# A change to a kernel

A Trainium2 kernel in raw Bass. Each change is traced through the code before it is run; then its result is given, and at the end why.

## The inputs

The reference program's inputs, by name, type and shape:

~~~text
L0_attn_a_x: float32 [8, 512, 128]
L0_attn_a_Wq: float32 [128, 128]
L0_attn_a_bq: float32 [128]
L0_attn_a_Wk: float32 [128, 128]
L0_attn_a_bk: float32 [128]
L0_attn_a_Wv: float32 [128, 128]
L0_attn_a_bv: float32 [128]
L0_attn_a_Wo: float32 [128, 128]
L0_attn_a_bo: float32 [128]
L0_attn_a_alpha: float32 [16, 5]
L0_attn_a_phi: float32 [16, 5]
L0_attn_a_temperature: float32 [1]
L0_attn_a_gamma: float32 [128]
L0_attn_a_beta: float32 [128]
L0_attn_b_Wq: float32 [128, 128]
L0_attn_b_bq: float32 [128]
L0_attn_b_Wk: float32 [128, 128]
L0_attn_b_bk: float32 [128]
L0_attn_b_Wv: float32 [128, 128]
L0_attn_b_bv: float32 [128]
L0_attn_b_dist_emb: float32 [511, 8]
L0_ffn_W_router: float32 [128, 8]
L0_ffn_W_up: float32 [8, 128, 512]
L0_ffn_W_down: float32 [8, 512, 128]
L0_ffn_W_sh_up: float32 [128, 512]
L0_ffn_W_sh_down: float32 [512, 128]
~~~

## The kernel

This version passes the check below. Parts that the changes do not touch are left out, as marked.

~~~python
from contextlib import ExitStack
import numpy as np
import concourse.bass as bass
from concourse import mybir
F32 = mybir.dt.float32
BF16 = mybir.dt.bfloat16
I32 = mybir.dt.int32
U32 = mybir.dt.uint32
ALU = mybir.AluOpType
ACT = mybir.ActivationFunctionType
AX = mybir.AxisListType
P = 128
B, L, D = 8, 512, 128
H, HD = 16, 8
QT = L // P
NT = B * QT
HG = 4
NG = B * H // HG
GPB = H // HG
VW = HD + 1
FREQS = (31.0, 37.0, 41.0, 43.0, 47.0)
NF = len(FREQS)
# ... lines 23 to 27 left out
TILES = 72
MAX_POS = 256
FAR = 120.0
ACT_LAST = (0,)
LEFT = "hhhmml"
RIGHT = "mhlhmh"
# ... lines 34 to 39 stand in the diff
SHARP = 2.0 * float(np.sqrt(HD))
def build(nc, a):
    ctx = ExitStack()
    with ctx:
        dram = {
            n: nc.dram_tensor(n, (B * H, NR, L), BF16, kind="Internal").ap()
            for n in ("qa_parts", "ka_parts", "qb_parts", "kb_parts")
        }
        dram["xn"] = nc.dram_tensor("xn", (NT * P, D), F32, kind="Internal").ap()
        dram["ys"] = nc.dram_tensor("ys", (TILES * P, D), F32, kind="Internal").ap()
        dram["t_parts"] = nc.dram_tensor("t_parts", (NR, 2, WIN), BF16, kind="Internal").ap()
        dram["v_b"] = nc.dram_tensor("v_b", (B, P, GPB * QT * HG * VW), F32, kind="Internal").ap()
        def sb(c, name, shape, dt=F32):
            return c.enter_context(nc.sbuf_tensor(name, shape, dt))
        def ps(c, name, shape, dt=F32):
            return c.enter_context(nc.psum_tensor(name, shape, dt))
        held = []
        def sem(c, name):
            held.append(nc.alloc_semaphore(name=name))
            return held[-1]
# ... lines 60 to 63 left out
        dram["wave_out"] = nc.dram_tensor("wave_out", (NG + 1, P, L), F32, kind="Internal").ap()
        ident = sb(ctx, "ident", [P, P])
        mv = sb(ctx, "mv", [P, NT, 2])
        rstd = sb(ctx, "rstd", [P, NT])
        with ExitStack() as c:
            V = sb(c, "V", [P, NG + 1, QT, HG, VW])
            params = sb(c, "params", [P, GPB, 3, HG * NF])
            bound = sb(c, "bound", [P, 1])
            with ExitStack() as c2:
                X = sb(c2, "X", [P, NT, D])
                project_block(nc, sb, ps, sem, "a", a, X, V, ident, mv, rstd, dram, params, bound)
            wave_attention(nc, sb, ps, sem, a, V, ident, dram, params, bound)
        X = sb(ctx, "X2", [P, NT, D])
        wave_output(nc, sb, ps, sem, a, X, ident, mv, rstd, dram)
# ... lines 78 to 88 stand in the diff
        block = c.enter_context(nc.Block())
        @block.sync
        def _(sp):
            sp.dma_start(a["out"].rearrange("b (t p) d -> p (b t) d", p=P), X[:]).then_inc(stored, 16)
            sp.wait_ge(stored, 16)
def layer_norm(nc, sb, sem, name, src, mv, rstd):
    with ExitStack() as c:
# ... lines 96 to 105 left out
        block = c.enter_context(nc.Block())
        @block.vector
        def _(dve):
            for t in range(NT):
                dve.bn_stats(stats[:, t, :], src[:, t, :]).then_inc(stat, 1)
            for t in range(NT):
                dve.wait_ge(stat, t + 1)
                dve.bn_aggr(mv[:, t, :], stats[:, t, :]).then_inc(aggr, 1)
            dve.wait_ge(aggr, NT)
            dve.tensor_scalar(var[:], mv[:, :, 1], 1e-5, None, ALU.add).then_inc(var_ready, 1)
            dve.wait_ge(root_ready, 1)
            dve.reciprocal(t1[:], root[:]).then_inc(step, 1)
            dve.wait_ge(step, 1)
            dve.tensor_tensor(t2[:], t1[:], t1[:], ALU.mult).then_inc(step, 1)
            dve.wait_ge(step, 2)
            dve.scalar_tensor_tensor(out=t2[:], in0=t2[:], scalar=-0.5, in1=var[:],
                                     op0=ALU.mult, op1=ALU.mult).then_inc(step, 1)
            dve.wait_ge(step, 3)
            dve.tensor_scalar(t2[:], t2[:], 1.5, None, ALU.add).then_inc(step, 1)
            dve.wait_ge(step, 4)
            dve.tensor_tensor(rstd[:], t1[:], t2[:], ALU.mult).then_inc(step, 1)
        @block.scalar
# ... lines 128 to 134 stand in the diff
    NS = len(sides)
    SPLIT = (0, 2 * QT, NT)
    with ExitStack() as c:
        wq = sb(c, layer + "_wq", [P, D])
        wk = sb(c, layer + "_wk", [P, D])
        wv = sb(c, layer + "_wv", [P, D])
# ... lines 141 to 152 left out
        full = [sb(c, f"{layer}_full{s}", [P, 2, L]) for s in range(NS)]
        rest = [sb(c, f"{layer}_rest{s}", [P, 2, L]) for s in range(NS)]
        part = {(s, w): sb(c, f"{layer}_part{s}{w}", [P, 2, L], BF16) for s in range(NS) for w in "hml"}
# ... lines 156 to 158 left out
        raw = sb(c, layer + "_raw", [P, 2, H * NF])
        turns = sb(c, layer + "_turns", [P, H * NF])
# ... lines 161 to 172 left out
        x_loaded = [sem(c, f"{layer}_x_loaded{b}") for b in range(B)] if wave else []
# ... lines 174 to 195 left out
        stored = [[sem(c, f"{layer}_stored{s}{u}") for u in range(2)] for s in range(NS)]
# ... lines 197 to 199 left out
        t_loaded = sem(c, layer + "_t_loaded")
        t_step = sem(c, layer + "_t_step")
        t_stored = sem(c, layer + "_t_stored")
        block = c.enter_context(nc.Block())
        nload = 6 + (3 if wave else 0)
        each = 16 * len(PLACES[LEFT])
        @block.sync
        def _(sp):
            x = a["x"].rearrange("b (t p) d -> b p t d", p=P)
            def load_x(b):
                sp.dma_start(X[:, b * QT:(b + 1) * QT, :], x[b]).then_inc(x_loaded[b], 16)
            def send(b):
                u = b % 2
                for s, (_, dst, order) in enumerate(sides):
                    for w, first, step, count in PLACES[order]:
                        sp.wait_ge({"h": high, "m": mid, "l": low}[w], b * NS + s + 1)
                        sp.dma_start(
                            dram[dst][b * H:(b + 1) * H, :, :].rearrange("h (d r) n -> (h d) r n", d=HD)
                            [:, first:first + step * (count - 1) + 1:step, :],
                            part[s, w][:, u, :].rearrange("p (a n) -> p a n", a=1).to_broadcast((P, count, L))
                        ).then_inc(stored[s][u], 16)
                if not wave:
                    sp.wait_ge(v_taken, (b + 1) * QT)
                    sp.dma_start(dram["v_b"][b, :, :],
                                 Vs[:, u].rearrange("p g t h d -> p (g t h d)")).then_inc(v_stored[u], 16)
            if wave:
# ... lines 226 to 228 left out
                sp.dma_start(raw[:, 0, :], a["phi"].to_broadcast((P, H * NF))).then_inc(small, 16)
                sp.dma_start(raw[:, 1, :], a["alpha"].to_broadcast((P, H * NF))).then_inc(small, 16)
            for t, src in ((wq, "wq"), (wk, "wk"), (wv, "wv")):
                sp.dma_start(t[:], a[layer + "_" + src]).then_inc(small, 16)
            for t, src in ((bq, "bq"), (bk, "bk")):
                sp.dma_start(t[:], a[layer + "_" + src]).then_inc(small, 16)
            sp.dma_start(bv[:], a[layer + "_bv"].to_broadcast((P, D))).then_inc(small, 16)
            if wave:
                for b in range(2, B):
                    load_x(b)
# ... lines 239 to 246 stand in the diff
                        for w, first, step, count in PLACES[order]:
                            sp.dma_start(
                                dram["t_parts"][:, way, :].rearrange("(d r) n -> d r n", d=HD)
# ... lines 250 to 255 stand in the diff
                for s in range(NS):
                    sp.wait_ge(stored[s][u], each * (B // 2))
            if wave:
                sp.wait_ge(t_stored, 32 * len(PLACES[LEFT]))
        @block.vector
        def _(dve):
            def statistics(k):
                lo, hi = SPLIT[k], SPLIT[k + 1]
                some = slice(lo, hi)
                for t in range(lo, hi):
                    if wave and t % QT == 0:
                        dve.wait_ge(x_loaded[t // QT], 16)
                    dve.bn_stats(stats[:, t, :], X[:, t, :]).then_inc(stat, 1)
                for t in range(lo, hi):
                    dve.wait_ge(stat, t + 1)
                    dve.bn_aggr(mv[:, t, :], stats[:, t, :]).then_inc(aggr, 1)
                dve.wait_ge(aggr, hi)
                dve.tensor_scalar(var[:, some], mv[:, some, 1], 1e-5, None, ALU.add).then_inc(var_ready, 1)
# ... lines 274 to 283 left out
                dve.tensor_tensor(rstd[:, some], t1[:, some], t2[:, some], ALU.mult).then_inc(norm, 1)
# ... lines 285 to 301 left out
            def residues(b):
                u = b % 2
                for s in range(NS):
                    dve.wait_ge(high, b * NS + s + 1)
# ... lines 306 to 310 left out
            def lows(b):
                u = b % 2
                for s in range(NS):
                    dve.wait_ge(mid, b * NS + s + 1)
                    if b >= 2:
                        dve.wait_ge(stored[s][u], each * (b // 2))
                    dve.tensor_tensor(part[s, "l"][:, u, :], rest[s][:, u, :], part[s, "m"][:, u, :],
                                      ALU.subtract).then_inc(low, 1)
            if wave:
# ... lines 320 to 330 left out
                dve.memset(V[:, 0, :, :, :], 1.0).then_inc(ones_made, 1)
                dve.memset(V[:, 1:, :, :, HD:VW], 1.0).then_inc(ones_made, 1)
# ... lines 333 to 349 left out
            if wave:
                dve.wait_ge(topped, NS * B)
                dve.tensor_reduce(topr[:], top[:], AX.X, ALU.max).then_inc(topped, 1)
# ... lines 353 to 360 left out
                for w in range(2):
                    dve.tensor_copy(params[:, :, w, :],
                                    raw[:, w, :].rearrange("p (g n) -> p g n", g=GPB)).then_inc(prep, 1)
                phases = raw[:, 0, :].rearrange("p (h f) -> p h f", f=NF)
                for f in range(NF):
                    dve.scalar_tensor_tensor(
                        out=later[:].rearrange("p (h f) -> p h f", f=NF)[:, :, f], in0=phases[:, :, 0],
# ... lines 368 to 373 stand in the diff
                pool.memset(ident[:], 0.0).then_inc(made, 1)
                pool.memset(t_full[:], 0.0).then_inc(t_clear, 1)
                pool.wait_ge(made, 1)
                pool.affine_select(out=ident[:], in_=ident[:], compare_op=ALU.not_equal, fill=1.0,
                                   base=0, pattern=[[-1, P]], channel_multiplier=1).then_inc(ident_made, 1)
                pool.wait_ge(t_loaded, 32)
                pool.tensor_scalar(t_full[:], t_full[:], SHARP, None, ALU.mult).then_inc(t_step, 1)
                pool.wait_ge(t_step, 1)
                pool.tensor_copy(t_part["h"][:], t_full[:]).then_inc(t_step, 1)
                pool.wait_ge(t_step, 2)
                pool.tensor_tensor(t_rest[:], t_full[:], t_part["h"][:], ALU.subtract).then_inc(t_step, 1)
                pool.wait_ge(t_step, 3)
                pool.tensor_copy(t_part["m"][:], t_rest[:]).then_inc(t_step, 1)
                pool.wait_ge(t_step, 4)
                pool.tensor_tensor(t_rest[:], t_rest[:], t_part["m"][:], ALU.subtract).then_inc(t_step, 1)
                pool.wait_ge(t_step, 5)
                pool.tensor_copy(t_part["l"][:], t_rest[:]).then_inc(t_step, 1)
                pool.wait_ge(topped, NS * B + 1)
                pool.partition_all_reduce(topa[:], topr[:], P, bass.bass_isa.ReduceOp.max).then_inc(topped, 1)
                pool.wait_ge(topped, NS * B + 2)
                pool.tensor_tensor(bound[:], topa[:, 0:1], topa[:, 1:2], ALU.mult).then_inc(topped, 1)
        @block.scalar
        def _(act):
            def find_roots(k):
                some = slice(SPLIT[k], SPLIT[k + 1])
# ... lines 399 to 405 left out
            def take_side(b, s):
                u = b % 2
                if b >= 2:
                    act.wait_ge(residue, (b - 2) * NS + s + 1)
# ... lines 410 to 418 left out
                if b >= 2:
                    act.wait_ge(stored[s][u], each * (b // 2))
                act.copy(part[s, "h"][:, u, :], full[s][:, u, :]).then_inc(high, 1)
            def take_rest(b, s):
                act.wait_ge(residue, b * NS + s + 1)
# ... lines 424 to 426 left out
            act.wait_ge(prep, 5 if wave else 2)
# ... lines 428 to 437 left out
        def _(pe):
# ... lines 439 to 466 left out
def wave_attention(nc, sb, ps, sem, a, V, ident, dram, params, bound):
    N = QT * L
    HALF = N // 2
    SR, AR = 2, 2 * HG
# ... lines 471 to 474 left out
    with ExitStack() as c:
# ... lines 476 to 479 left out
        wave = sb(c, "wave", [P, 2, NF, N])
# ... lines 481 to 512 left out
        block = c.enter_context(nc.Block())
        def load(sp, g, u):
            for dst, src in ((qp, "qa_parts"), (kp, "ka_parts")):
                sp.dma_start(dst[:, u, :, :], dram[src][bass.ds(g * HG, HG), :, :]
                             .rearrange("h r n -> r h n")).then_inc(qk_loaded[u], 16)
        @block.sync
        def _(sp):
            for u in range(2):
                load(sp, u, u)
            def pair(gg, last):
                for u in range(2):
                    g = gg * 2 + u
                    sp.wait_ge(out_taken, g + 1 + C_TAKEN)
                    sp.dma_start(dram["wave_out"][bass.ds(g, 1), :, :].rearrange("g p n -> p (g n)"),
                                 og[:]).then_inc(out_stored, 16)
                    if not last:
                        sp.wait_ge(s_ps, (g + 1) * 2 * HG + C_SPS)
                        load(sp, g + 2, u)
            with sp.Fori(0, NG // 2 - 1) as gg:
                pair(gg, False)
            pair(NG // 2 - 1, True)
            sp.wait_ge(out_taken, NG + 1 + C_TAKEN)
            sp.dma_start(dram["wave_out"][NG, :, :], og[:]).then_inc(out_stored, 16)
            sp.wait_ge(out_stored, 16 * (NG + 1) + C_STORED)
        @block.gpsimd
        def _(pool):
            pool.tensor_copy(par[:, 0, :, :], params[:, 0, :, :]).then_inc(par_ready, 1)
# ... lines 540 to 561 left out
            pool.tensor_copy(Vg[:, 0, :, :, :], V[:, NG, :, :, :]).then_inc(v_ready, 1)
        @block.tensor
        def _(pe):
# ... lines 565 to 569 left out
            def make_scores(n, u, h, half):
                pe.wait_ge(s_ready, n * 2 + half + C_SREADY)
# ... lines 572 to 628 left out
        def _(act):
            def take_scores(n, u, h, ng, half, general):
                cols = slice(half * HALF, (half + 1) * HALF)
                act.wait_ge(s_ps, n * 2 + half + 1 + C_SPS)
# ... lines 633 to 696 left out
        def _(dve):
            def make_turns(n, u, h, f, general):
                at = wave[:, h % 2, f, :]
                src, scalar, row = first[:, h % SR, :], FREQS[0] / FREQS[f], 2
                if general:
                    per, src, row = 1.0 / FREQS[f], s[:, h % SR, :], 0
                    k = n * (3 * NF) + 3 * f
                    dve.tensor_scalar(at, src, per, ROUND, ALU.mult, ALU.add).then_inc(reduced, 1)
                    dve.wait_ge(reduced, k + 1)
                    dve.tensor_scalar(at, at, ROUND, None, ALU.subtract).then_inc(reduced, 1)
# ... lines 707 to 710 left out
                    src, scalar = at, float(2 ** FRAC)
                dve.tensor_scalar(angle[:, h % 2, f, :], src, scalar, par[:, u, row, h * NF + f:h * NF + f + 1],
                                  ALU.mult, ALU.add).then_inc(turned if f < NF - 1 else last_turned, 1)
            def make_angles(n, u, h, gs, general):
                dve.wait_ge(s_ready, gs + (h + 1) * 2 + C_SREADY)
                per_head = NF - 1 if general else NF - 2
                for f in range(NF + 1):
# ... lines 718 to 725 left out
                    if f:
                        at = angle[:, h % 2, f - 1, :]
                        if f == 1 and not general:
                            at = first[:, h % SR, :]
# ... lines 730 to 735 left out
            def add_sine(n, u, h, f):
                dve.wait_ge(sine, n * NF + f + 1 + C_SINE)
                for half in range(2):
                    cols = slice(half * HALF, (half + 1) * HALF)
                    if f == PE_F:
                        dve.wait_ge(summed, n * 2 + half + 1 + C_SUMMED)
                        other = psA[:, half * 2:half * 2 + 2, :].rearrange("p a n -> p (a n)")
                    else:
                        dve.wait_ge(added, n * ADDS + (f - PE_F - 1) * 2 + half + 1 + C_ADDED)
# ... lines 745 to 764 left out
            dve.tensor_scalar(far[:], bound[:], FAR * min(FREQS) / HD, None, ALU.is_ge).then_inc(far_ready, 1)
# ... lines 766 to 778 left out
def wave_output(nc, sb, ps, sem, a, X, ident, mv, rstd, dram):
    with ExitStack() as c:
        Y = sb(c, "Y", [P, NT, D])
        with ExitStack() as c2:
# ... lines 783 to 801 left out
            block = c2.enter_context(nc.Block())
            @block.sync
            def _(sp):
                sp.sem_inc(t_ps, 1)
                sp.sem_inc(y_ready, QT)
                sp.sem_inc(o_ready, 1)
                sp.sem_inc(g_ps, 2)
                sp.dma_start(wo[:], a["wo"]).then_inc(loaded, 16)
                sp.dma_start(bo[:], a["bo"].to_broadcast((P, D))).then_inc(loaded, 16)
                sp.dma_start(X[:], a["x"].rearrange("b (t p) d -> p (b t) d", p=P)).then_inc(loaded, 16)
                with sp.Fori(0, B // 2) as bb:
                    for u in range(2):
                        sp.wait_ge(g_ps, bb * 2 + u + 1)
                        sp.dma_start(o[:, u, :, :], dram["wave_out"][bass.ds((bb * 2 + u) * GPB + 1, GPB), :, :]
                                     .rearrange("g p n -> p g n")).then_inc(o_loaded[u], 16)
                sp.wait_ge(loaded, 48)
            @block.scalar
            def _(act):
                with act.Fori(0, B) as b:
                    act.wait_ge(t_ps, b + 2)
                    act.copy(oT[:], psT[:]).then_inc(t_ready, 1)
            @block.tensor
            def _(pe):
                pe.wait_ge(loaded, 48)
                with pe.Fori(0, B // 2) as bb:
                    for u in range(2):
                        b = bb * 2 + u
                        pe.wait_ge(o_loaded[u], bb * 16 + 16)
                        pe.wait_ge(o_ready, b + 1)
                        for qt in range(QT):
                            for g in range(GPB):
                                mm = pe.transpose(psG[:, qt, g, :, :].rearrange("p h n -> p (h n)"),
                                                  o[:, u, g, qt * P:(qt + 1) * P], ident[:])
                        mm.then_inc(g_ps, 1)
                        pe.wait_ge(o_ready, b + 2)
                        for qt in range(QT):
                            mm = pe.transpose(psT[:, qt * P:(qt + 1) * P], oq[:, qt, :], ident[:])
                        mm.then_inc(t_ps, 1)
                        pe.wait_ge(t_ready, b + 1)
                        pe.wait_ge(y_ready, b * QT + QT)
                        for qt in range(QT):
                            mm = pe.matmul(psY[:, qt, :], oT[:, qt * P:(qt + 1) * P], wo[:], start=True, stop=True)
                        mm.then_inc(y_ps, 1)
            @block.vector
            def _(dve):
                dve.wait_ge(loaded, 48)
                with dve.Fori(0, B) as b:
                    dve.wait_ge(g_ps, b + 3)
                    dve.tensor_scalar(orec[:, 0, :, :], psG[:, :, :, :, HD].rearrange("p q g h -> p q (g h)"),
                                      1e-10, None, ALU.add).then_inc(o_sum, 1)
                    dve.wait_ge(o_sum, b + 1)
                    dve.reciprocal(orec[:, 1, :, :], orec[:, 0, :, :]).then_inc(o_rec, 1)
                    dve.wait_ge(o_rec, b + 1)
                    dve.wait_ge(t_ps, b + 1)
                    dve.tensor_tensor(oq[:].rearrange("p q (h d) -> p q h d", h=H),
                                      psG[:, :, :, :, 0:HD].rearrange("p q g h d -> p q (g h) d"),
                                      orec[:, 1, :, :].rearrange("p q (h o) -> p q h o", o=1)
                                      .to_broadcast((P, QT, H, HD)), ALU.mult).then_inc(o_ready, 1)
                    dve.wait_ge(y_ps, b + 1)
                    for qt in range(QT):
                        dve.tensor_tensor(Y[:, bass.ds(b * QT + qt, 1), :].rearrange("p a n -> p (a n)"),
                                          psY[:, qt, :], bo[:], ALU.add).then_inc(y_ready, 1)
        layer_norm(nc, sb, sem, "lny", Y, mv, rstd)
        with ExitStack() as c2:
# ... lines 866 to 869 left out
            block = c2.enter_context(nc.Block())
            HALF_T = NT // 2
            @block.sync
            def _(sp):
                sp.dma_start(gamma[:], a["gamma"].to_broadcast((P, D))).then_inc(loaded, 16)
                sp.dma_start(beta[:], a["beta"].to_broadcast((P, D))).then_inc(loaded, 16)
                sp.wait_ge(loaded, 32)
            @block.vector
            def _(dve):
                for t in range(NT):
                    dve.tensor_scalar(Y[:, t, :], Y[:, t, :], mv[:, t, 0:1], rstd[:, t:t + 1],
                                      ALU.subtract, ALU.mult).then_inc(step, 1)
                dve.wait_ge(loaded, 32)
                dve.wait_ge(step, NT)
                wide = (P, NT, D)
                dve.tensor_tensor(Y[:], Y[:], gamma[:].rearrange("p (o d) -> p o d", o=1).to_broadcast(wide),
                                  ALU.mult).then_inc(step, 1)
                dve.tensor_tensor(X[:], X[:], beta[:].rearrange("p (o d) -> p o d", o=1).to_broadcast(wide),
                                  ALU.add).then_inc(step, 1)
                dve.wait_ge(step, NT + 2)
                dve.tensor_tensor(X[:], X[:], Y[:], ALU.add).then_inc(step, 1)
def experts(nc, sb, ps, sem, name, a, X, ident, mv, rstd, dram):
# ... lines 892 to 902 left out
    with ExitStack() as c:
# ... lines 904 to 936 left out
        rows = sb(c, name + "_rows", [P, NT, 2, P], BF16)
# ... lines 938 to 990 left out
        block = c.enter_context(nc.Block())
        @block.sync
        def _(sp):
            def store(g):
                sp.wait_ge(ys_ready, g + 1)
                sp.dma_start(y_d[g * GT * P:(g + 1) * GT * P, :].rearrange("(t p) d -> p t d", p=P),
                             ys[:, g % 2, :].rearrange("p (t d) -> p t d", d=D)).then_inc(ys_stored[g % 2], 16)
            sp.dma_start(wr[:], a["w_router"]).then_inc(wr_loaded, 16)
            sp.dma_start(su[:], a["w_sh_up"]).then_inc(shared_loaded, 16)
            sp.dma_start(sd[:], a["w_sh_down"]).then_inc(shared_loaded, 16)
            sp.dma_start(wu[:], a["w_up"]).then_inc(experts_loaded, 16)
            sp.dma_start(wd[:], a["w_down"]).then_inc(experts_loaded, 16)
            for b in range(B):
                sp.wait_ge(xn_ready, (b + 1) * QT)
                sp.dma_start(xn_d[b * L:(b + 1) * L, :].rearrange("(t p) d -> p t d", p=P),
                             xn[:, b * QT:(b + 1) * QT, :]).then_inc(xn_stored, 16)
            for g in range(NG_T):
                store(g)
            sp.wait_ge(xn_stored, 16 * B)
            for i in range(2):
                sp.wait_ge(ys_stored[i], 16 * (NG_T // 2))
        @block.gpsimd
        def _(pool):
# ... lines 1014 to 1052 left out
        def _(dve):
# ... lines 1054 to 1063 left out
            dve.tensor_reduce(top[:, 0, :], prob[:], AX.X, ALU.max).then_inc(step, 1)
# ... lines 1065 to 1069 left out
            dve.tensor_reduce(best[:, 0, :], first[:], AX.X, ALU.max).then_inc(step, 1)
# ... lines 1071 to 1076 left out
            dve.tensor_reduce(top[:, 1, :], rest[:], AX.X, ALU.max).then_inc(step, 1)
# ... lines 1078 to 1082 left out
            dve.tensor_reduce(best[:, 1, :], second[:], AX.X, ALU.max).then_inc(step, 1)
# ... lines 1084 to 1127 left out
            dve.tensor_reduce(slotf[:, 0, :], first[:], AX.X, ALU.add).then_inc(step, 1)
            dve.tensor_reduce(slotf[:, 1, :], second[:], AX.X, ALU.add).then_inc(step, 1)
# ... lines 1130 to 1164 left out
            dve.tensor_reduce(owner[:], past[:], AX.X, ALU.add).then_inc(step, 1)
# ... lines 1166 to 1195 left out
            for n in range(NSCAT):
# ... lines 1197 to 1202 left out
                dve.scalar_tensor_tensor(out=X[:, t, :], in0=yg[:, n % RING_Y, :], scalar=wts[:, k, t:t + 1],
                                         in1=X[:, t, :], op0=ALU.mult, op1=ALU.add).then_inc(combined, 1)
        @block.scalar
        def _(act):
            for b in range(B):
                act.wait_ge(t_ps, b + 1)
                act.copy(xnT[:, b, :], pp[:, b % 2, :]).then_inc(t_ready, 1)
            act.wait_ge(logits, 1)
            act.activation(prob[:], psR, ACT.Sigmoid).then_inc(prob_ready, 1)
            for n in range(B * HT):
                act.wait_ge(s_up, n + 1)
                if n >= 2:
                    act.wait_ge(s_hid, n - 1)
                act.activation(relu[:, n % 2, :], pp[:, U_BANKS[n % 3], :], ACT.Relu).then_inc(s_relued, 1)
                act.wait_ge(s_relued, n + 1)
                if n >= 2:
                    act.wait_ge(s_down, n - 1)
                act.activation(hid[:, n % 2, :], relu[:, n % 2, :], ACT.Square).then_inc(s_hid, 1)
            def take_rows(g):
                act.wait_ge(xs_turned, g + 1)
                if g >= 2:
                    act.wait_ge(up, (g - 1) * GT)
                act.copy(xsT[:, g % 2, :], pp[:, g % 2, :]).then_inc(xsT_ready, 1)
            take_rows(0)
            for i in range(TILES):
                if i % GT == 2 and i // GT + 1 < NG_T:
                    take_rows(i // GT + 1)
                act.wait_ge(h_ready, i + 1)
                if i >= 3:
                    act.wait_ge(down, i - 2)
                act.activation(hT[:, i % 3, :], h[:, i % 3, :], ACT.Square).then_inc(hT_ready, 1)
        @block.tensor
        def _(pe):
# ... lines 1236 to 1266 left out
            SUMS = (16, 18, 20, 22)
            def sum_tokens(part):
                each = NT // len(SUMS)
# ... lines 1270 to 1329 left out
            which = {}
            for i in range(TILES + 2):
                if i < TILES:
                    which[i] = rows_up(i)
                    if i % GT == 1 and i // GT + 1 < NG_T:
# ... lines 1335 to 1347 stand in the diff
    NPAIR = BH // 2
    RING = 3
    NQUAD = BH // HG
    RING_W = 4
    KS = QT - 1
    KB = 2
    def tile_of(u):
        q, t = divmod(u, QT)
        return t if q % 2 == 0 else QT - 1 - t
    def ks_of(u):
        return (0, 1, 2, 0)[tile_of(u)] if u // (QT * QT) % 2 == 0 else (2, 1, 0, 2)[tile_of(u)]
    def kb_of(u):
        return (tile_of(u) + u // (QT * QT)) % 2
    def chunks(kind, u):
        return [(kind, u, k) for k in range(4)]
    def unit_head(u, q):
        c, r2 = chunks("c", u), chunks("r2", u + 1)
        if q is None:
            return [step for k in range(4) for step in (c[k], r2[k])] + chunks("r1", u + 1)
        r1 = chunks("r1", u + 1)
        return [c[0], ("pv", q, 6), r2[0], c[1], ("o", q, 0), r2[1], c[2], r2[2], c[3], r2[3], r1[0],
                ("pv", q, 7), r1[1], r1[2], r1[3], ("o", q, 1)]
    def unit_mixed(u):
        c, r1, r2 = chunks("c", u), chunks("r1", u + 1), chunks("r2", u + 1)
        return [c[0], r1[0], c[1], r1[1], r1[2], r1[3], c[2], r2[0], c[3], r2[1], r2[2], r2[3]]
    def unit_turned(u, q):
        c = chunks("c", u)
        r1, r2 = (chunks("r1", u + 1), chunks("r2", u + 1)) if q + 1 < NQ else ([], [])
# ... lines 1376 to 1403 left out
    fill = {step: n for n, step in enumerate(fills)}
    by_act = {step: n + 1 for n, step in enumerate(s for s in fills if s[0] in ("r1", "r2", "e"))}
    taken_by_dve = {"add": "c", "ctx": "o"}
    by_dve = {(taken_by_dve[kind], i, k): n + 1
              for n, (kind, i, k) in enumerate(s for s in dve_plan if s[0] in taken_by_dve)}
    def first_uses(buffer_of):
        there, out = {}, {}
        for u in range(NU):
            at, tile = buffer_of(u), (u // (QT * QT), tile_of(u))
            was, last = there.get(at, (None, None))
            if was != tile:
                out[u] = last
            there[at] = (tile, u)
        return out
    k_loads, k_spreads = first_uses(ks_of), first_uses(kb_of)
    def k_landed(u):
        return sum(1 for v in k_loads if v <= u and ks_of(v) == ks_of(u))
    def spread_steps():
        for kind, i in (("q", 0), ("k", 0), ("k", 1)):
            yield kind, i
        for q in range(NQ):
# ... lines 1425 to 1427 left out
            if q + 1 < NQ:
                yield "q", q + 1
                for v in (u + QT, u + QT + 1):
                    if v in k_spreads:
                        yield "k", v
# ... lines 1433 to 1441 stand in the diff
        S = sb(c, "S", [P, BH, L])
        W = sb(c, "W", [P, RING_W, 2, L])
        Vb = sb(c, "Vb", [P, NB, GPB, QT, HG, VW])
        mx = sb(c, "mx", [P, BH, QT])
        m = sb(c, "m", [P, BH])
        rec = sb(c, "drec", [P, H])
# ... lines 1448 to 1458 stand in the diff
        filled = sem(c, "filled")
        act_took = sem(c, "act_took")
        dve_took = sem(c, "dve_took")
        maxed = sem(c, "maxed")
        m_ready = sem(c, "m_ready")
# ... lines 1464 to 1506 stand in the diff
                for v in k_loads:
                    if k_loads[v] == u:
                        load_k(v)
                if u % QT == QT - 1 and u // QT + 2 < NQ:
                    load_q(u // QT + 2)
                if (u + 1) % (QT * QT) == 0 and u + 1 < NU:
                    load_v((u + 1) // (QT * QT))
            for landed, n in ((t_loaded, 32), (v_loaded, 16 * B), (qs_loaded[0], 16 * NQ), (qs_loaded[1], 16 * NQ)):
                sp.wait_ge(landed, n)
            for at in range(KS):
# ... lines 1517 to 1553 stand in the diff
                if n >= RING:
                    old = fills[n - RING]
                    if old in by_act:
                        pe.wait_ge(act_took, by_act[old])
                    else:
                        pe.wait_ge(dve_took, by_dve[old])
                return psR[:, n % RING, :, :]
            def positions(kind, u, k):
                q, kt = u // QT, tile_of(u)
                qt = q % QT
                if kind == "r1":
                    src, way, w0 = qb, 1, L - 1 + P * kt - P * qt
                    if u % QT == 0 and k % 2 == 0:
                        pe.wait_ge(qb_ready, 4 * q + k + 2)
                else:
                    src, way, w0 = kb[:, kb_of(u), :, :, :], 0, L - 1 + P * qt - P * kt
                    if u in k_spreads and k % 2 == 0:
                        pe.wait_ge(kb_ready, 4 * k_order.index(u) + k + 2)
                n = fill[kind, u, k]
                slot = free_slot(n)
                for j in range(CP // 2):
                    pair = k * (CP // 2) + j
                    w = w0 - 2 * pair
                    out = slot[:, j // 8, :].rearrange("p (n h) -> p n h", h=BH)
                    mm = pe.matmul(out[:, 2 * (j % 8):2 * (j % 8) + 2, :], T[:, way, w:w + P],
                                   src[:, pair, :, :], start=(j % 8 == 0), stop=True,
                                   skip_group_check=True)
                mm.then_inc(filled, 1)
            def content(u, k):
                q = u // QT
                if k == 0:
                    pe.wait_ge(act_took, by_act["r1", u, CH - 1])
                    pe.wait_ge(ks_loaded[ks_of(u)], 32 * k_landed(u))
# ... lines 1587 to 1594 left out
                mm.then_inc(filled, 1)
            def turn(q, j):
                slot = free_slot(fill["e", q, j])
                for i in range(2):
                    pe.wait_ge(shifted, q * BH + 2 * j + i + 1)
                    for kt in range(QT):
                        mm = pe.matmul(slot[:, i, kt * P:(kt + 1) * P], S[:, 2 * j + i, kt * P:(kt + 1) * P],
                                       ident[:], start=(kt == 0), stop=True, is_transpose=True,
                                       skip_group_check=True)
                mm.then_inc(filled, 1)
# ... lines 1605 to 1617 left out
                                       start=(kt == 0), stop=(kt == QT - 1), skip_group_check=True)
                mm.then_inc(pv, 1)
            def outputs(q, i):
                pe.wait_ge(o_taken, q * NB + i + 1)
                slot = free_slot(fill["o", q, i])
                for g in range(GPB):
# ... lines 1624 to 1630 stand in the diff
                    positions(kind, i, k)
                elif kind == "c":
                    content(i, k)
                elif kind == "e":
                    turn(i, k)
                elif kind == "pv":
                    values(i, k)
                elif kind == "o":
                    outputs(i, k)
        @block.scalar
        def _(act):
            def keep(kind, u, k):
                n = fill[kind, u, k]
                act.wait_ge(filled, n + 1)
                kt = tile_of(u)
                if kind == "r1":
                    if u % QT == 1:
                        act.wait_ge(dve_took, by_dve["c", u - 1, 3])
                    dst = r1[:, u % 2, :, :]
                else:
                    dst = r1[:, 1, :, :] if u % QT == 0 else S[:, :, kt * P:(kt + 1) * P]
                act.copy(dst[:, :, k * CP:(k + 1) * CP],
                         psR[:, n % RING, :, :].rearrange("p a (n h) -> p h (a n)", h=BH)).then_inc(act_took, 1)
            def weigh(q, j):
                n = fill["e", q, j]
                act.wait_ge(filled, n + 1)
# ... lines 1657 to 1662 left out
            def take(q, i):
                if q or i:
                    act.wait_ge(filled, fill["o", q - (i == 0), 1 - i] + 1)
# ... lines 1666 to 1675 left out
        def _(dve):
            def add(u, k):
# ... lines 1678 to 1682 left out
                dve.wait_ge(filled, n + 1)
                if k == 0:
                    dve.wait_ge(act_took, by_act["r2", u, CH - 1])
                dve.tensor_tensor(part, psR[:, n % RING, :, :].rearrange("p a (h n) -> p (a h) n", n=P), second,
                                  ALU.add).then_inc(dve_took, 1)
            def maximum(u, k):
                q, kt = u // QT, tile_of(u)
                hs = slice(k * HB, (k + 1) * HB)
                dve.wait_ge(dve_took, by_dve["c", u, k])
                dve.tensor_reduce(mx[:, hs, kt], S[:, hs, kt * P:(kt + 1) * P], AX.X, ALU.max).then_inc(maxed, 1)
                if u % QT == QT - 1:
                    dve.wait_ge(maxed, 4 * u + k + 1)
                    dve.tensor_reduce(m[:, hs], mx[:, hs, :], AX.X, ALU.max).then_inc(m_ready, 1)
# ... lines 1696 to 1699 left out
            def context(q, i):
                at = (q * NB + i) * 2
                b, qt = q // QT * NB + i, q % QT
                n = fill["o", q, i]
                out = psR[:, n % RING, 0, :].rearrange("p (h n) -> p h n", n=P // HG)
                dve.wait_ge(filled, n + 1)
                dve.reciprocal(rec[:], out[:, :, HD]).then_inc(ctx_step, 1)
                dve.wait_ge(ctx_step, at + 1)
                dve.tensor_tensor(out[:, :, 0:HD], out[:, :, 0:HD],
                                  rec[:].rearrange("p (h a) -> p h a", a=1).to_broadcast((P, H, HD)),
                                  ALU.mult).then_inc(ctx_step, 1)
                dve.wait_ge(ctx_step, at + 2)
# ... lines 1712 to 1725 stand in the diff
                elif kind == "max":
                    maximum(i, k)
                elif kind == "sub":
                    subtract(i, k)
                else:
# ... lines 1731 to 1734 left out
def kernel(**inputs):
# ... lines 1736 to 1740 left out
    at = MAX_POS - 1 + distance
    at = np.where(at < 0, at + 2 * MAX_POS - 1, at)
    at = np.minimum(at, 2 * MAX_POS - 2)
    table = x["L0_attn_b_dist_emb"][at].T
    data = {
# ... lines 1746 to 1749 left out
        "wo": x["L0_attn_a_Wo"].T,
# ... lines 1751 to 1761 left out
    for layer in "ab":
# ... lines 1763 to 1765 left out
    data = {f"in_{k}": np.ascontiguousarray(v) for k, v in data.items()}
# ... lines 1767 to 1773 left out
~~~

## The check

Each version is built for the chip and then run in the instruction-level simulator with its race detector on. The run must end, and the outputs must be finite and agree with the reference within bounds. A version can fail by a data race, a semaphore race, a deadlock, NaN or inf, wrong values, a read of memory that it has not written, or a refusal by the build. The simulator fills memory that was never written with NaN and refuses most reads of bytes that still belong to an earlier tile. The race detector takes semaphore waits and drains, with what follows from them, as order. Queue order serves between TensorE's matmuls and transposes, except in the row-tile case below; on another engine it does not order a compute instruction's write after an earlier compute instruction's read, whatever the distance. It also counts as data races, when nothing orders them, two engines on one PSUM bank and 32-partition quadrant, reads included; two matmuls from different row tiles of one tiling mode into one bank and quadrant; and two Pool instructions in which different Q7 cores both read or both write the same 16 partitions, the cores being counted from each operand's start partition. A wait on an engine's compute instruction covers its earlier compute instructions. Most reads of SBUF or PSUM bytes last written under another tensor's name are refused, padding included.

## Change 1, to the kernel above

~~~diff
--- before.py
+++ after.py
@@ -34,6 +34,7 @@
 PLACES = {LEFT: (("h", 0, 1, 3), ("m", 3, 1, 2), ("l", 5, 1, 1)), RIGHT: (("h", 1, 2, 3), ("m", 0, 4, 2), ("l", 2, 1, 1))}
 NR = len(LEFT) * HD
 ODD = 64
+ROWS = ODD + NR
 FRAC = 24
 ROUND = float(3 * 2 ** 22)
 WIN = 2 * L
@@ -78,11 +79,27 @@
         layer_norm(nc, sb, sem, "lnf1", X, mv, rstd)
         experts(nc, sb, ps, sem, "f1", a, X, ident, mv, rstd, dram)
         clear_semaphores()
-        project_block(nc, sb, ps, sem, "b", a, X, None, ident, mv, rstd, dram, None, None)
-        distance_attention(nc, sb, ps, sem, a, X, ident, dram)
+        with ExitStack() as c:
+            near = FirstTiles(c, sb, sem)
+            project_block(nc, sb, ps, sem, "b", a, X, None, ident, mv, rstd, dram, None, None, near)
+            distance_attention(nc, sb, ps, sem, a, X, ident, dram, near)
         layer_norm(nc, sb, sem, "lnf2", X, mv, rstd)
         experts(nc, sb, ps, sem, "f2", a, X, ident, mv, rstd, dram)
         last_block(nc, sem, a, X)
+class FirstTiles:
+    def __init__(self, c, sb, sem):
+        self.T = sb(c, "T", [ROWS, 2, WIN], BF16)
+        self.qs = sb(c, "qs", [ROWS, 2, 2 * H, P], BF16)
+        self.ks = sb(c, "ks", [ROWS, QT - 1, 2 * H, P], BF16)
+        self.t_loaded = sem(c, "t_windows_loaded")
+        self.qs_loaded = [sem(c, f"qs_loaded{i}") for i in range(2)]
+        self.ks_loaded = [sem(c, f"ks_loaded{i}") for i in range(QT - 1)]
+        self.rows_zeroed = sem(c, "rows_zeroed")
+    def load_tile(self, sp, dst, src, g, t, landed):
+        for at in (0, ODD):
+            sp.dma_start(dst[at:at + NR, :, :],
+                         src[g * 2 * H:(g + 1) * 2 * H, :, t * P:(t + 1) * P]
+                         .rearrange("h r n -> r h n")).then_inc(landed, 16)
 def last_block(nc, sem, a, X):
     with ExitStack() as c:
         stored = sem(c, "out_stored")
@@ -128,7 +145,7 @@
         def _(act):
             act.wait_ge(var_ready, 1)
             act.activation(root[:], var[:], ACT.Sqrt).then_inc(root_ready, 1)
-def project_block(nc, sb, ps, sem, layer, a, X, V, ident, mv, rstd, dram, params, bound):
+def project_block(nc, sb, ps, sem, layer, a, X, V, ident, mv, rstd, dram, params, bound, near=None):
     wave = layer == "a"
     sides = [("q", "qa_parts", LEFT), ("k", "ka_parts", RIGHT)] if wave else \
             [("q", "qb_parts", LEFT), ("k", "kb_parts", RIGHT)]
@@ -239,8 +256,20 @@
                 sp.wait_ge(t_clear, 1)
                 sp.dma_start(t_full[:, 0, 0:WIN - 1], a["table_up"]).then_inc(t_loaded, 16)
                 sp.dma_start(t_full[:, 1, 0:WIN - 1], a["table_down"]).then_inc(t_loaded, 16)
+            if not wave:
+                sp.wait_ge(near.rows_zeroed, 1)
+                for at in (0, ODD):
+                    sp.dma_start(near.T[at:at + NR, :, at // ODD:WIN],
+                                 dram["t_parts"][:, :, 0:WIN - at // ODD]).then_inc(near.t_loaded, 16)
             for b in range(B):
                 send(b)
+                if not wave and b == B - 3:
+                    for u in range(2):
+                        for s in range(NS):
+                            sp.wait_ge(stored[s][u], each)
+                    sp.wait_ge(near.rows_zeroed, 3)
+                    near.load_tile(sp, near.qs[:, 0, :, :], dram["qb_parts"], 0, 0, near.qs_loaded[0])
+                    near.load_tile(sp, near.ks[:, 0, :, :], dram["kb_parts"], 0, 0, near.ks_loaded[0])
                 if wave and b == B - 2:
                     sp.wait_ge(t_step, 6)
                     for way, order in enumerate((LEFT, RIGHT)):
@@ -250,6 +279,10 @@
                                 [:, first:first + step * (count - 1) + 1:step, :],
                                 t_part[w][:, way, :].rearrange("p (a n) -> p a n", a=1).to_broadcast((HD, count, WIN))
                             ).then_inc(t_stored, 16)
+            if not wave:
+                sp.wait_ge(near.rows_zeroed, 6)
+                for t in range(1, QT - 1):
+                    near.load_tile(sp, near.ks[:, t, :, :], dram["kb_parts"], 0, t, near.ks_loaded[t])
             for u in range(2):
                 if not wave:
                     sp.wait_ge(v_stored[u], 16 * (B // 2))
@@ -368,6 +401,14 @@
                         scalar=-FREQS[0] / FREQS[f], in1=phases[:, :, f], op0=ALU.mult, op1=ALU.add).then_inc(prep, 1)
                 dve.wait_ge(prep, 11 + NF)
                 dve.tensor_copy(params[:, :, 2, :], later[:].rearrange("p (g n) -> p g n", g=GPB)).then_inc(prep, 1)
+        if not wave:
+            @block.gpsimd
+            def _(pool):
+                pool.memset(near.T[:], 0.0).then_inc(near.rows_zeroed, 1)
+                pool.memset(near.qs[32:64, 0, :, :], 0.0).then_inc(near.rows_zeroed, 1)
+                for t in range(QT - 1):
+                    pool.memset(near.ks[32:64, t, :, :], 0.0).then_inc(near.rows_zeroed, 1)
+                pool.memset(near.qs[32:64, 1, :, :], 0.0).then_inc(near.rows_zeroed, 1)
         if wave:
             @block.gpsimd
             def _(pool):
@@ -1335,13 +1376,12 @@
                         turn_rows(i // GT + 1)
                 if i >= 2:
                     rows_down(i - 2, which[i - 2])
-def distance_attention(nc, sb, ps, sem, a, X, ident, dram):
+def distance_attention(nc, sb, ps, sem, a, X, ident, dram, near):
     PAIRS = P // 2
     NB = 2
     BH = NB * H
     NQ = B // NB * QT
     NU = NQ * QT
-    ROWS = ODD + NR
     CH = 4
     CP = P // CH
     HB = BH // 4
@@ -1433,9 +1473,8 @@
     spreads = list(spread_steps())
     k_order = [u for kind, u in spreads if kind == "k"]
     with ExitStack() as c:
-        T = sb(c, "T", [ROWS, 2, WIN], BF16)
-        qs = sb(c, "qs", [ROWS, 2, BH, P], BF16)
-        ks = sb(c, "ks", [ROWS, KS, BH, P], BF16)
+        T, qs, ks = near.T, near.qs, near.ks
+        t_loaded, qs_loaded, ks_loaded = near.t_loaded, near.qs_loaded, near.ks_loaded
         qb = sb(c, "qb", [ROWS, PAIRS, 2, BH], BF16)
         kb = sb(c, "kb", [ROWS, KB, PAIRS, 2, BH], BF16)
         r1 = sb(c, "r1", [P, 2, BH, P])
@@ -1448,11 +1487,7 @@
         oS = sb(c, "oS", [P, L])
         psR = ps(c, "psR", [P, RING, 2, L])
         psO = ps(c, "psDO", [P, NB, GPB, P])
-        t_loaded = sem(c, "t_windows_loaded")
-        qs_loaded = [sem(c, f"qs_loaded{i}") for i in range(2)]
-        ks_loaded = [sem(c, f"ks_loaded{i}") for i in range(KS)]
         v_loaded = sem(c, "vb_loaded")
-        rows_zeroed = sem(c, "rows_zeroed")
         zeroed = sem(c, "zeroed")
         qb_ready = sem(c, "qb_ready")
         kb_ready = sem(c, "kb_ready")
@@ -1464,43 +1499,35 @@
         shifted = sem(c, "shifted")
         pv = sem(c, "pv")
         psO_clear = sem(c, "psO_clear")
+        qb_clear = sem(c, "qb_clear")
         o_taken = sem(c, "o_taken")
         ctx_step = sem(c, "ctx_step")
         block = c.enter_context(nc.Block())
+        def spread(engine, dst, src, half, ready):
+            pairs = slice(half * PAIRS // 2, (half + 1) * PAIRS // 2)
+            for odd in range(2):
+                rows = slice(odd * ODD, odd * ODD + NR)
+                engine.tensor_copy(
+                    dst[rows, pairs, odd, :],
+                    src[rows, :, :].rearrange("r h (n two) -> r n h two", two=2)[:, pairs, :, odd]
+                ).then_inc(ready, 1)
         @block.sync
         def _(sp):
-            def load(dst, src, q, t, landed):
-                g = q // QT
-                for at in (0, ODD):
-                    sp.dma_start(dst[at:at + NR, :, :],
-                                 dram[src][g * BH:(g + 1) * BH, :, t * P:(t + 1) * P]
-                                 .rearrange("h r n -> r h n")).then_inc(landed, 16)
             def load_q(q):
                 if q >= 2:
                     sp.wait_ge(filled, fill["c", (q - 2) * QT + QT - 1, 3] + 1)
-                load(qs[:, q % 2, :, :], "qb_parts", q, q % QT, qs_loaded[q % 2])
+                near.load_tile(sp, qs[:, q % 2, :, :], dram["qb_parts"], q // QT, q % QT, qs_loaded[q % 2])
             def load_k(u):
                 if k_loads[u] is not None:
                     sp.wait_ge(filled, fill["c", k_loads[u], 3] + 1)
-                load(ks[:, ks_of(u), :, :], "kb_parts", u // QT, tile_of(u), ks_loaded[ks_of(u)])
+                near.load_tile(sp, ks[:, ks_of(u), :, :], dram["kb_parts"], u // (QT * QT), tile_of(u),
+                               ks_loaded[ks_of(u)])
             def load_v(g):
                 if g:
                     sp.wait_ge(pv, g * QT * NQUAD)
                 for i in range(NB):
                     sp.dma_start(Vb[:, i, :, :, :, :].rearrange("p g t h d -> p (g t h d)"),
                                  dram["v_b"][g * NB + i, :, :]).then_inc(v_loaded, 16)
-            sp.wait_ge(rows_zeroed, 1)
-            load_q(0)
-            sp.wait_ge(rows_zeroed, 2)
-            load_k(0)
-            sp.wait_ge(rows_zeroed, 3)
-            for at in (0, ODD):
-                sp.dma_start(T[at:at + NR, :, at // ODD:WIN],
-                             dram["t_parts"][:, :, 0:WIN - at // ODD]).then_inc(t_loaded, 16)
-            for u in (1, 2):
-                sp.wait_ge(rows_zeroed, 3 + u)
-                load_k(u)
-            sp.wait_ge(rows_zeroed, 6)
             load_q(1)
             load_v(0)
             for u in range(NU):
@@ -1517,37 +1544,24 @@
                 sp.wait_ge(ks_loaded[at], 32 * sum(1 for u in k_loads if ks_of(u) == at))
         @block.gpsimd
         def _(pool):
-            def spread(dst, src, half, ready):
-                pairs = slice(half * PAIRS // 2, (half + 1) * PAIRS // 2)
-                for odd in range(2):
-                    rows = slice(odd * ODD, odd * ODD + NR)
-                    pool.tensor_copy(
-                        dst[rows, pairs, odd, :],
-                        src[rows, :, :].rearrange("r h (n two) -> r n h two", two=2)[:, pairs, :, odd]
-                    ).then_inc(ready, 1)
             def spread_q(q):
                 pool.wait_ge(qs_loaded[q % 2], 32 * (q // 2 + 1))
                 for half in range(2):
-                    if q:
-                        pool.wait_ge(filled, fill["r1", q * QT - 1, 2 * half + 1] + 1)
-                    spread(qb, qs[:, q % 2, :, :], half, qb_ready)
+                    pool.wait_ge(filled, fill["r1", q * QT - 1, 2 * half + 1] + 1)
+                    spread(pool, qb, qs[:, q % 2, :, :], half, qb_ready)
             def spread_k(u):
                 pool.wait_ge(ks_loaded[ks_of(u)], 32 * k_landed(u))
-                if k_spreads[u] is not None:
-                    pool.wait_ge(filled, fill["r2", k_spreads[u], CH - 1] + 1)
+                pool.wait_ge(filled, fill["r2", k_spreads[u], CH - 1] + 1)
                 for half in range(2):
-                    spread(kb[:, kb_of(u), :, :, :], ks[:, ks_of(u), :, :], half, kb_ready)
-            pool.memset(kb[:, 0, :, :, :], 0.0).then_inc(zeroed, 1)
-            pool.wait_ge(zeroed, 2)
-            for kind, i in spreads:
+                    spread(pool, kb[:, kb_of(u), :, :, :], ks[:, ks_of(u), :, :], half, kb_ready)
+            for i in range(KB):
+                pool.memset(kb[:, i, :, :, :], 0.0).then_inc(zeroed, 1)
+            pool.wait_ge(kb_ready, 8)
+            for kind, i in spreads[3:]:
                 if kind == "q":
                     spread_q(i)
                 elif i in k_spreads:
                     spread_k(i)
-                if (kind, i) == ("k", 0):
-                    pool.wait_ge(kb_ready, 4)
-                    pool.memset(kb[:, 1, :, :, :], 0.0).then_inc(zeroed, 1)
-                    pool.wait_ge(zeroed, 3)
         @block.tensor
         def _(pe):
             def free_slot(n):
@@ -1624,7 +1638,6 @@
                     mm = pe.transpose(slot[:, 0, g * P:(g + 1) * P], oS[:, g * P:(g + 1) * P], ident[:])
                 mm.then_inc(filled, 1)
             pe.wait_ge(t_loaded, 32)
-            pe.wait_ge(zeroed, 2)
             pe.wait_ge(psO_clear, 1)
             for kind, i, k in plan:
                 if kind in ("r1", "r2"):
@@ -1712,14 +1725,17 @@
                 dve.tensor_tensor(X[:, b * QT + qt, :].rearrange("p (h d) -> p h d", d=HD),
                                   X[:, b * QT + qt, :].rearrange("p (h d) -> p h d", d=HD), out[:, :, 0:HD],
                                   ALU.add).then_inc(dve_took, 1)
-            dve.memset(qs[32:64, 0, :, :], 0.0).then_inc(rows_zeroed, 1)
-            dve.memset(ks[32:64, 0, :, :], 0.0).then_inc(rows_zeroed, 1)
-            dve.memset(T[:], 0.0).then_inc(rows_zeroed, 1)
-            dve.memset(qb[:], 0.0).then_inc(zeroed, 1)
-            for i in range(1, KS):
-                dve.memset(ks[32:64, i, :, :], 0.0).then_inc(rows_zeroed, 1)
-            dve.memset(qs[32:64, 1, :, :], 0.0).then_inc(rows_zeroed, 1)
             dve.memset(psO[:], 0.0).then_inc(psO_clear, 1)
+            dve.memset(qb[:], 0.0).then_inc(qb_clear, 1)
+            dve.wait_ge(qb_clear, 1)
+            dve.wait_ge(qs_loaded[0], 32)
+            for half in range(2):
+                spread(dve, qb, qs[:, 0, :, :], half, qb_ready)
+            for u in range(2):
+                dve.wait_ge(zeroed, u + 1)
+                dve.wait_ge(ks_loaded[ks_of(u)], 32)
+                for half in range(2):
+                    spread(dve, kb[:, kb_of(u), :, :, :], ks[:, ks_of(u), :, :], half, kb_ready)
             for kind, i, k in dve_plan:
                 if kind == "add":
                     add(i, k)
~~~

### Trace

1. The hunks, in order.
- `ROWS` = 64 + 48 = 112 becomes global.
- `build`: `FirstTiles` is allocated around `project_block("b")` and `distance_attention`. It holds `T`, `qs`, `ks`, their load semaphores and `rows_zeroed`.
- `project_block` takes `near`.
- SP, layer b: the `T` load after `rows_zeroed` ≥ 1. After `send(5)` come the `stored` waits, `rows_zeroed` ≥ 3, and the loads of `qs[:,0]` and `ks[:,0]`. After the loop come `rows_zeroed` ≥ 6 and the loads of `ks[:,1]` and `ks[:,2]`.
- A new Pool block for layer b holds six memsets, moved from DVE.
- `distance_attention`: aliases, the new `qb_clear`, a shared `spread`, and the SP prologue removed.
- Pool: both `kb` memsets, `wait_ge(kb_ready, 8)`, then `spreads[3:]`.
- PE loses `wait_ge(zeroed, 2)`. DVE does the first three spreads.

2. Space and operands. `T` takes 2·1024·2 = 4096 bytes per partition, `qs` 2·32·128·2 = 16384, and `ks` 24576. That is 45056 bytes newly live during the projection. Several allocations are left out, so no total can be formed. The Pool memsets and DVE copies touch SBUF only. The copies have one SBUF input, starting at partition 0 or 64.

3. The new Pool block against itself. The increments run `T` → 1, `qs[32:64,0]` → 2, `ks[32:64,0..2]` → 3, 4, 5, `qs[32:64,1]` → 6. No wait stands between them. Do two of them collide under the Q7 rule of the check?
- Cores are counted from each operand's start partition. `near.T[:]` starts at 0, so partitions 32–47 fall to core 2 and 48–63 to core 3.
- `near.qs[32:64, 0, :, :]` starts at 32, so partitions 32–47 fall to core 0 and 48–63 to core 1.
- Both instructions write. Different cores therefore write the same 16 partitions.
- The tensors differ, but the check words the rule by partitions and not by bytes.
- The Trainium skill, "GPSIMD Engine Reference", warns that consecutive Pool instructions are no barrier between cores: a core starts the next instruction while others still write the previous one.
- The line after `pool.memset(near.T[:], 0.0)` is the `qs` memset, with no `pool.wait_ge(near.rows_zeroed, 1)` between them. The pair is unordered on every schedule, which is a data race by the stated rule.
- The five memsets at `32:64` share one core mapping and do not collide with each other.

4. Does the passing code contradict that reading?
- `memset(ident)` and `memset(t_full)` run back to back, but both start at partition 0, so each partition keeps its core.
- In `spread`, rows 0:48 and 64:112 are disjoint.
- The old sequence ran `spread(... ("k", 0))`, then `pool.wait_ge(kb_ready, 4)`, then `pool.memset(kb[:, 1])`. The spread writes slot 0 and the memset writes slot 1, so the bytes are disjoint. The odd copy writes partitions 64–111 with cores 0–2, while the memset uses cores 4–6 there.
- That wait has no byte dependency to serve, and the same holds for `wait_ge(zeroed, 3)` before the next q spread. Both fit the partition rule and support step 3.

5. The `T` load. The memset of `T` is covered by `sp.wait_ge(near.rows_zeroed, 1)`. The source `t_parts` was completed in layer a by `sp.wait_ge(t_stored, 32 * len(PLACES[LEFT]))`. The two DMAs write rows 0:48 and 64:112. Rows 48:64 and column 0 of the odd rows keep the zeros. `pe.wait_ge(t_loaded, 32)` still precedes the reads.

6. The first tile loads at b = 5. `each` = 48. They read `qb_parts[0:32]` and `kb_parts[0:32]`, that is batches 0 and 1. The wait is `stored[s][u] ≥ 48`. Can later increments meet it?
- `send(0)`, `send(2)` and `send(4)` all raise `stored[s][0]`.
- `send(2)` waits on `high` ≥ 2·2+s+1. ACT raises that only after `act.wait_ge(stored[s][u], each * (b // 2))` = 48.
- So batch 0's 48 precedes batch 2's DMAs, and batch 2's 96 precedes batch 4's. The same holds for u = 1.
- At b = 5 the semaphore lies between 96 and 144, the wait passes at once, and 48 is reached only by the first batch's three DMAs. The data is ordered.
- The memsets of rows 32:64 overlap the loaded rows 32:48. `rows_zeroed` ≥ 3 covers `qs[:,0]` and `ks[:,0]`, and ≥ 6 covers the rest, including `qs[:,1]` for `load_q(1)` later on SP.

7. Tile indices. `tile_of(0..2)` = 0, 1, 2 and `ks_of` = 0, 1, 2 with g = 0, which matches `load_tile(..., 0, t, ks_loaded[t])`. In `load_k`, the old g was `(u // QT) // QT`, equal to `u // (QT * QT)`. For u = 63 both give 3, heads 96:128. The totals are unchanged: `qs_loaded[0]` gets 32 for each of 8 even q, 256 = 16·NQ. `project_block` does not wait for these DMAs at its end. Their tensors outlive the block, and `dve.wait_ge(qs_loaded[0], 32)`, `dve.wait_ge(ks_loaded[...], 32)`, Pool's wait on `ks_loaded` in `spread_k` and the wait in `content` order the readers.

8. The DVE prologue. `qb_clear` ≥ 1 orders the memset before the four copies into `qb`, and `qb_ready` reaches 4. For u = 0, `zeroed` ≥ 1 covers `kb[:,0]`. For u = 1, `zeroed` ≥ 2 covers `kb[:,1]`, with `kb_of(1)` = 1. `kb_ready` reaches 8. PE waits on `qb_ready` ≥ 2 and `kb_ready` ≥ 2 for u = 0, and ≥ 6 for u = 1. These follow the memsets through DVE's waits, so the dropped `zeroed` wait is replaced.

9. Pool in `distance_attention`. The two `kb` memsets both start at partition 0. `pool.wait_ge(kb_ready, 8)` follows DVE's `zeroed` ≥ 2, so both memsets finish before Pool's odd-row copies. It also keeps Pool's increments behind DVE's, and covers DVE's earlier `qb_ready` increments, so the counts stay unambiguous.
- `spreads[3:]` has q ≥ 1, so `fill["r1", q * QT - 1, ...]` exists.
- `k_spreads[u]` is None only at the first use of a slot, u = 0 and u = 1, both now on DVE. At u = 16, `tile_of` = 0 and `kb_of` = 1, a slot already used.
- PE's first fills need the `T` load and DVE's prologue, which needs the Pool memsets and loads already issued. No cycle forms.

10. Weighing. The loads, indices, counts and DVE spreads close on printed waits. The riskiest of them, the early read of `qb_parts`, closes through `act.wait_ge(stored[s][u], each * (b // 2))`. SBUF growth of 44 KiB remains an unquantified build risk. The fault found is step 3: the Pool memset of `T` from partition 0 and the memsets from partition 32 have different cores writing partitions 32–63, with no wait between them. It arises on every schedule at the start of layer b's projection. The forecast is a data race.

Verdict before the run: it fails with a data race (chance of passing: 17 in 100).

### Result

The version failed with a data race.

~~~text
RaceCondition: Serialization hazard (Pool instruction with Q7 core 2 writing SBUF partitions 32-47 then Pool instruction with Q7 core 0 writing SBUF partitions 32-47): the earlier instruction is Pool instruction #615 and engine Pool is only synchronized with Pool instructions through #614 when the current instruction issues; two Q7 cores both reading, or both writing, the same 16 SBUF partitions at the same time can corrupt data and hang the Pool engine (seen on trn2 hardware). Make the Pool engine wait for the earlier instruction's completion before it issues the current one.
Earlier instruction:
I-13307 :  PL Memset out=[dt.bfloat16@T_set:[[2048, 112], [1, 2048]]] mode=Const constant=0  update:S[rows_zeroed]++1
Current instruction:
I-13308 :  PL Memset out=[dt.bfloat16@qs_set+262144:[[8192, 32], [1, 4096]]] mode=Const constant=0  update:S[rows_zeroed]++1
~~~

## Trying a fix

Step 3 found this fault. Pool instruction #615 is the memset of T_set from partition 0, whose core 2 writes partitions 32-47. The current instruction, the memset of qs_set, starts at 32 and gives them to core 0. Synchronization reaches only #614, so a wait for #615 is missing.

~~~diff
--- before.py
+++ after.py
@@ -406,4 +406,5 @@
             def _(pool):
                 pool.memset(near.T[:], 0.0).then_inc(near.rows_zeroed, 1)
+                pool.wait_ge(near.rows_zeroed, 1)
                 pool.memset(near.qs[32:64, 0, :, :], 0.0).then_inc(near.rows_zeroed, 1)
                 for t in range(QT - 1):
~~~

The first increment of rows_zeroed comes from the memset of T, and the later five are issued after the wait, so no count moves and no cycle forms. The five memsets at 32:64 share one core mapping. The next Pool writes from partition 0, to kb, stand in a later block. The build evidently reached the race check. What remains is a hidden fault in the early loads or the DVE spreads, which steps 6 to 9 found ordered. Chance of passing: 87 in 100.

The patched version passed the check.

The run confirms that one wait after the memset of `T` ends the reported race, and that the simulator finds no further fault; the patched version was not run on a chip. The patch cures the fault with real order and keeps the whole change. It gives up only the overlap of the `T` memset with the five memsets at `32:64`, which all need that order.

## Why change 1 failed

The rule that decides the case comes from the check and the message: two Pool instructions may not, without order between them, have different Q7 cores writing the same 16 partitions, with cores counted from each operand's start partition. Before the change these memsets ran on DVE, where the rule does not apply.

The message reports possible corruption and a hang, as seen on trn2.

The trace in hindsight. Step 3 decided it. One point of step 4 was false: what followed the old `pool.wait_ge(zeroed, 3)` was the spread `("k", 1)`, not a q spread, and it writes the `kb[:, 1]` just zeroed, so that wait did serve a byte dependency and lends step 3 no support. Step 4 inferred the purpose of the old `pool.wait_ge(kb_ready, 4)`, and the result fits that inference without proving it. Step 4's `ident`/`t_full` case rested on the left-out allocation of `t_full`, and step 9 in part on left-out lines of `spread_steps`. The patched version adds one wait and no allocation; that change 1 was built and reached the race check had already settled the space doubt of steps 2 and 10, and the pass settles, in the simulator, the ordering of the early `qb_parts` read.

To carry over. When memsets or copies move from DVE to Pool, compare the start partitions of Pool instructions that may run together, neighbours or not, output with output and input with input. Where different cores would both write or both read the same 16 partitions, look for a wait that covers the earlier instruction, even if the tensors differ.
